# A change to a kernel

A Trainium2 kernel in raw Bass. Each change is traced through the code before it is run; then its result is given, and at the end why.

## The inputs

From the reference program:

~~~python
kernel_name = 'mk_dlrm_tower_d1_rec_r8_151c11'
~~~

The reference program's inputs, by name, type and shape:

~~~text
r_dense_t: float32 [512, 256]
ids: int32 [512, 26]
tbl_0: float32 [12500, 64]
tbl_1: float32 [1000, 64]
tbl_2: float32 [12500, 64]
tbl_3: float32 [1000, 64]
tbl_4: float32 [1000, 64]
tbl_5: float32 [125000, 64]
tbl_6: float32 [125000, 64]
tbl_7: float32 [12500, 64]
tbl_8: float32 [125000, 64]
tbl_9: float32 [12500, 64]
tbl_10: float32 [1000, 64]
tbl_11: float32 [1250, 64]
tbl_12: float32 [1000, 64]
tbl_13: float32 [12500, 64]
tbl_14: float32 [1250, 64]
tbl_15: float32 [1000, 64]
tbl_16: float32 [12500, 64]
tbl_17: float32 [1000, 64]
tbl_18: float32 [1250, 64]
tbl_19: float32 [1000, 64]
tbl_20: float32 [1000, 64]
tbl_21: float32 [1000, 64]
tbl_22: float32 [1000, 64]
tbl_23: float32 [12500, 64]
tbl_24: float32 [12500, 64]
tbl_25: float32 [1000, 64]
W_top1: float32 [768, 512]
b_top1: float32 [512]
W_top2: float32 [512, 256]
b_top2: float32 [256]
W_top3: float32 [256, 1]
L0_rec_Wd: float32 [128, 256]
L0_rec_gd: float32 [128]
L0_rec_bd: float32 [128]
L0_rec_Ws: float32 [128, 64]
L0_rec_gs: float32 [128]
L0_rec_bs: float32 [128]
L0_rec_Wsi: float32 [32, 26]
L0_rec_gsi: float32 [32]
L0_rec_bsi: float32 [32]
L0_rec_Wl: float32 [512, 528]
L0_rec_gl: float32 [512]
L0_rec_bl: float32 [512]
~~~

## The kernel

This version passes the check below. Parts that the changes do not touch are left out, as marked.

~~~python
from contextlib import ExitStack
import numpy as np
import concourse.bass as bass
from concourse import mybir
VOCAB = [12500, 1000, 12500, 1000, 1000, 125000, 125000, 12500, 125000, 12500, 1000, 1250, 1000,
         12500, 1250, 1000, 12500, 1000, 1250, 1000, 1000, 1000, 1000, 12500, 12500, 1000]
B, NF, D, E, PJ = 512, len(VOCAB), 64, 128, 32
DENSE, UO, USED, H1, H2 = 256, 512, 384, 512, 256
P = 128
NBLK = B // P
HALF = P // 2
NPAIR = HALF * NF // P
US = 512 // PJ
UNITS = HALF // US
NU = NBLK * UNITS
NCOL = PJ + 2
QG = PJ // 4
G8 = 8
NL = 5
ZA = 3 * QG * G8
ZF = NCOL * G8
SPAN = 6
EPS = 1e-5
COLS = [("lbq", NL), ("lgq", NL), ("lbp", NL), ("lgp", NL), ("lh", NL), ("bp", 1), ("gp", 1), ("bs", 1), ("gd", 1), ("bd", 1),
        ("gl", USED // P), ("bl", USED // P), ("b1", H1 // P), ("b2", H2 // P), ("w3", H2 // P)]
def chunk_samples(c):
    return (P * c) // NF, (P * c + P - 1) // NF
def last_pair(m):
    return (US * NF * (m + 1) - 1) // P
def unit_pairs(m):
    return range(last_pair(m - 1) + 1 if m else 0, last_pair(m) + 1)
def pairs_of_rows():
    k = np.arange(P)
    low = [8 * r for r in range(3)]
    p = np.where(k < 64, k // 2, np.where(k < 112, 8 + (k - 64) // 2, 16 + (k - 112) // 2))
    r = np.where(k < 64, 0, np.where(k < 112, 1, 2))
    q = np.array(low)[r][:, None] + 4 * (k % 2)[:, None] + np.arange(4)
    first = np.concatenate([np.repeat(p[:, None], 4, axis=1), (16 + k // 8)[:, None]], axis=1)
    second = np.concatenate([q, (24 + k % 8)[:, None]], axis=1)
    return first, second
def build(nc, tables, index, consts, small, ws_t, gs_row, wsi_rows, dense_t, wd_t, wl, wlx, w1, w2, out):
    F32, I32 = mybir.dt.float32, mybir.dt.int32
    ALU, ACT, AX = mybir.AluOpType, mybir.ActivationFunctionType, mybir.AxisListType
    with ExitStack() as ctx:
        def sb(name, shape, dt=F32):
            return ctx.enter_context(nc.sbuf_tensor(name, shape, dt))
        def sem(name):
            return ctx.enter_context(nc.semaphore(name))
        def bank(name):
            return ctx.enter_context(nc.psum_tensor(name, [P, 512], F32))
        zscr = nc.dram_tensor("zscr", (2, 4, UNITS, P, QG * G8), F32, kind="Internal").ap()
        zscr9 = nc.dram_tensor("zscr9", (2, UNITS, P, 2 * G8), F32, kind="Internal").ap()
# ... lines 53 to 59 left out
        dense_sb = sb("dense_sb", [P, DENSE // P, B])
# ... lines 61 to 63 left out
        w1_sb = sb("w1_sb", [P, (USED + DENSE) // P, H1])
# ... lines 65 to 68 left out
        col = {}
# ... lines 70 to 83 left out
        bias = sb("bias", [P, PJ])
# ... lines 85 to 94 left out
        w1g = sb("w1g", [P, USED // P, H1])
        b1p = sb("b1p", [P, H1 // P])
# ... lines 97 to 116 left out
        T = sb("T", [P, 2, 2, HALF, NCOL])
# ... lines 118 to 122 left out
        uss = sb("uss", [P, 1])
        usd = sb("usd", [P, 1])
        urs = sb("urs", [P, 1])
        un = sb("un", [P, USED])
        znT = sb("znT", [P, USED // P, P])
        h1 = sb("h1", [P, H1 // P, P])
        h2 = sb("h2", [P, H2 // P, P])
        ysb = sb("ysb", [1, B])
        pA = [bank("pA0"), bank("pA1")]
        pV = [bank("pV0"), bank("pV1")]
        pT = [bank("pT0"), bank("pT1")]
        pZ, pU = bank("pZ"), bank("pU")
        def upper_bank(k):
            return pA[0] if k == NBLK - 1 else pU
        def turn_bank(k):
            return {NBLK - 1: pA[1], NBLK - 2: pV[0]}.get(k, pU)
        def hidden_part(k, m):
            if k == NBLK - 1:
                return (pT[1], pV[1], pU, pZ)[m][:, 0:P]
            return (pT[0] if k == NBLK - 2 else pU)[:, P * m:P * (m + 1)]
        def hidden2_part(k, m):
            if k == NBLK - 1:
                return (pA[1], pT[0])[m][:, 0:P]
            return (pV[0] if k == NBLK - 2 else pU)[:, P * m:P * (m + 1)]
        def answer_bank(k):
            return {NBLK - 1: pA[0], NBLK - 2: pV[0]}.get(k, pU)
        ld_index, ld_const, ld_cols, ld_ws, ld_gs, ld_wsi = map(
            sem, ["ld_index", "ld_const", "ld_cols", "ld_ws", "ld_gs", "ld_wsi"])
        ld_dense, ld_wd, ld_wlx, ld_w1, ld_w2 = map(sem, ["ld_dense", "ld_wd", "ld_wlx", "ld_w1", "ld_w2"])
        ld_wl = [sem(f"ld_wl{i}") for i in range(NL)]
        idx_ready, fills_ready, wsc_ready, wsic_ready, wexp_ready = map(
            sem, ["idx_ready", "fills_ready", "wsc_ready", "wsic_ready", "wexp_ready"])
        wt_done, wt_sb, gm_done, gbd_ready = map(sem, ["wt_done", "wt_sb", "gm_done", "gbd_ready"])
        x_done, x_var, x_std, x_norm = map(sem, ["x_done", "x_var", "x_std", "x_norm"])
        xT_done, xT_sb, xsum_done, xsum_sb = map(sem, ["xT_done", "xT_sb", "xsum_done", "xsum_sb"])
        bias_done, bias_sb, beye_ready, wb_done, wb_sb, wrow_done, w9_ready, w_ready, wlm_sum, gg_ready, w9_sum, w9_mean, w9c_ready = map(
            sem, ["bias_done", "bias_sb", "beye_ready", "wb_done", "wb_sb", "wrow_done", "w9_ready", "w_ready", "wlm_sum", "gg_ready", "w9_sum", "w9_mean", "w9c_ready"])
        w1_ready, b1_done, b1_ready = map(sem, ["w1_ready", "b1_done", "b1_ready"])
        gathered = [sem(f"gathered{i}") for i in range(NU)]
        r_done, r_sb, g_done, e_mul, e_sum, e_var, e_std, e_rs, s_sb = map(
            sem, ["r_done", "r_sb", "g_done", "e_mul", "e_sum", "e_var", "e_std", "e_rs", "s_sb"])
        v_done, v_sb, y_done, t1_sb, t_sq, t_var, t_std, t_rs, t_sb, xcol_sb, xrow_sb = map(
            sem, ["v_done", "v_sb", "y_done", "t1_sb", "t_sq", "t_var", "t_std", "t_rs", "t_sb", "xcol_sb", "xrow_sb"])
        z_done, zs_sb, zr_sb = map(sem, ["z_done", "zs_sb", "zr_sb"])
        zw = [sem("zw0"), sem("zw1")]
        u_done, u_sq, u_std, u_rs, u_sb = map(sem, ["u_done", "u_sq", "u_std", "u_rs", "u_sb"])
        zT_done, zT_sb, h1_done, h1_sb, h2_done, h2_sb, o_done, o_sb, out_done = map(
            sem, ["zT_done", "zT_sb", "h1_done", "h1_sb", "h2_done", "h2_sb", "o_done", "o_sb", "out_done"])
        setup = sem("setup")
        block = ctx.enter_context(nc.Block())
        LAST = NBLK - 1
        U0, U1, MLP, TOP, ANS = UNITS + 3, UNITS + 4, UNITS + 5, UNITS + 6, UNITS + 7
        READS = 12
        def unit_rows(n):
            k, m = divmod(n, UNITS)
            pairs = unit_pairs(m)
            return NPAIR * k + pairs[0], len(pairs)
        def block_at(step, lag):
            k, m = divmod(step - lag, UNITS)
            return k if m == 0 and 0 <= k < LAST - 1 else None
        def tile_T(n):
            k, m = divmod(n, UNITS)
            return T[:, k % 2, :, US * m:US * (m + 1), :]
        def ahead(k):
            return UNITS - 2 if k == LAST else UNITS - 1
        def products(queue, k, units):
            a, z = 4 * units[0], 4 * (units[-1] + 1)
            for r, row, p, count in [(0, 0, 0, 64), (1, 64, 8, 48), (2, 112, 16, 16)]:
                src = zscr[k % 2, r].rearrange("m (s p) (h f) -> (p h) (m s) f", p=PJ, h=2)
                queue.dma_start(zr[row:row + count, a:z], src[2 * p:2 * p + count, a:z]).then_inc(zr_sb, 16)
        def singles(queue, k, units):
            a, z = 4 * units[0], 4 * (units[-1] + 1)
            src = zscr[k % 2, 3].rearrange("m (s p) (i g) -> (p i) (m s) g", p=PJ, g=G8)
            queue.dma_start(zr4[:, a:z], src[16 * QG:, a:z]).then_inc(zr_sb, 16)
            for r in range(2):
                src = zscr9[k % 2].rearrange("m (s p) (q g) -> q p (m s) g", p=PJ, q=2)
                queue.dma_start(z9[PJ * r:PJ * (r + 1), a:z], src[r][:, a:z]).then_inc(zr_sb, 16)
        @block.sync
        def _(sp):
            for dst, src, done in [(idx_in[:], index, ld_index), (ws_sb[:], ws_t, ld_ws), (const[:], consts, ld_const),
                                   (wsi_sb[:], wsi_rows, ld_wsi), (gs_sb[:], gs_row, ld_gs), (cols[:], small, ld_cols),
                                   (wd_sb[:], wd_t, ld_wd), (dense_sb[:], dense_t, ld_dense), (wlx_sb[:], wlx, ld_wlx)]:
                sp.dma_start(dst, src).then_inc(done, 16)
            for j in range(NL):
                if j % 2 == 0:
                    sp.wait_ge(r_done, 1 + j // 2)
                sp.dma_start(wl_sb[:, j, :], wl[:, j, :]).then_inc(ld_wl[j], 16)
            for c in range((USED + DENSE) // P):
                if c % 3 == 0:
                    sp.wait_ge(r_done, 4 + c // 3)
                first = P * c if P * c < USED else P * c + UO - USED
                sp.dma_start(w1_sb[:, c, :], w1[first:first + P, :]).then_inc(ld_w1, 16)
            sp.dma_start(w2_sb[:], w2.rearrange("(c p) n -> p c n", p=P)).then_inc(ld_w2, 16)
            for n in range(NU):
                k, m = divmod(n, UNITS)
                if m == 0 and k >= 2:
                    sp.wait_ge(zr_sb, 16 * READS * (k - 1))
                sp.wait_ge(zs_sb, n + 1)
                sp.dma_start(zscr[k % 2, :, m].rearrange("r p f -> p r f"),
                             zs[:, n % 2, 0:4 * QG * G8].rearrange("p (r f) -> p r f", r=4)).then_inc(zw[n % 2], 16)
                sp.dma_start(zscr9[k % 2, m], zs[:, n % 2, 4 * QG * G8:]).then_inc(zw[n % 2], 16)
                if m == ahead(k) - 1:
                    sp.wait_ge(zw[n % 2], 32 * (n // 2 + 1))
                    sp.wait_ge(zw[(n - 1) % 2], 32 * ((n - 1) // 2 + 1))
                    if k:
                        sp.wait_ge(u_done, k)
                    products(sp, k, range(0, m + 1))
                    singles(sp, k, range(0, m + 1))
                if m == UNITS - 1:
                    sp.wait_ge(zw[n % 2], 32 * (n // 2 + 1))
                    sp.wait_ge(zw[(n - 1) % 2], 32 * ((n - 1) // 2 + 1))
                    products(sp, k, range(ahead(k), UNITS))
                    if k < LAST:
                        singles(sp, k, range(ahead(k), UNITS))
            sp.wait_ge(o_sb, NBLK)
            sp.dma_start(out, ysb[:]).then_inc(out_done, 16)
            sp.wait_ge(out_done, 16)
        @block.gpsimd
        def _(pool):
            pool.wait_ge(idx_ready, 1)
            for n in range(NU):
                first, count = unit_rows(n)
                for j in range(first, first + count):
                    for h in range(2):
                        pool.indirect_dma_start(
                            out=rows[:, j, h * D:(h + 1) * D], out_offset=None, in_=tables,
                            in_offset=bass.IndirectOffsetOnAxis(ap=idx[:, 2 * j + h:2 * j + h + 1], axis=0),
                        ).then_inc(gathered[n], 16)
        @block.tensor
        def _(pe):
            mm = nc.tensor.matmul
            NK = (USED + DENSE) // P
            def transposes(n):
                first, count = unit_rows(n)
                if n >= 2:
                    pe.wait_ge(e_mul, n - 1)
                pe.wait_ge(gathered[n], 32 * count)
                for j in range(count):
                    got = nc.tensor.transpose(pA[n % 2][:, P * j:P * (j + 1)], rows[:, first + j, :], ident)
                got.then_inc(r_done, 1)
            def gram(n):
                _, count = unit_rows(n)
                pe.wait_ge(r_sb, n + 1)
                for j in range(count):
                    got = mm(pA[n % 2][:, P * j:P * (j + 1)], rowsT[:, n % 2, j, :], gbd[:], start=True, stop=True)
                got.then_inc(g_done, 1)
# ... lines 269 to 284 left out
            def embed(n):
                pe.wait_ge(v_sb, n + 1)
                for h in range(2):
                    if n:
                        pe.wait_ge(t1_sb, 2 * (n - 1) + h + 1)
                    mm(pT[h][:], wscg[D * h:D * (h + 1), :], vsb[D * h:D * (h + 1), n % 2, :],
                       start=True, stop=True).then_inc(y_done, 1)
            def interact(n):
                k = n // UNITS
                t = tile_T(n)
                pe.wait_ge(t_sb, 2 * (n + 1))
                pe.wait_ge(xcol_sb, k + 1)
                if n:
                    pe.wait_ge(zs_sb, n)
                for g in range(G8):
                    for s in range(4):
                        h, i = s // 2, 2 * g + s % 2
                        got = mm(pZ[PJ * s:PJ * (s + 1), NCOL * g:NCOL * (g + 1)], t[:, h, i, 0:PJ], t[:, h, i, :],
                                 start=True, stop=True)
                got.then_inc(z_done, 1)
            def upper(k, part):
                if part[0] == 0:
                    if k and k != LAST:
                        pe.wait_ge(o_sb, k)
                    pe.wait_ge(zr_sb, 16 * READS * (k + 1))
                    pe.wait_ge(xrow_sb, k + 1)
                    if k == 0:
                        pe.wait_ge(w_ready, NL)
                        pe.wait_ge(w9c_ready, 1)
                for j in part:
                    if j < 4:
                        mm(upper_bank(k)[:], zr[:].rearrange("p a (g j) -> p (a g) j", j=4)[:, :, j], wg[:, j, :],
                           start=j == 0, stop=False)
                    elif j == 4:
                        mm(upper_bank(k)[:], zr4[:].rearrange("p a g -> p (a g)"), wg[:, j, :], start=False, stop=False)
                    else:
                        mm(upper_bank(k)[:], z9[:].rearrange("p a g -> p (a g)"), w9c[:],
                           start=False, stop=True).then_inc(u_done, 1)
            def turn(k):
                pe.wait_ge(u_sb, k + 1)
                for c in range(USED // P):
                    got = nc.tensor.transpose(turn_bank(k)[:, P * c:P * (c + 1)], un[:, P * c:P * (c + 1)], ident)
                got.then_inc(zT_done, 1)
            def hidden1_dense(k):
                if k < LAST - 1:
                    pe.wait_ge(zT_sb, k + 1)
                else:
                    pe.wait_ge(t1_sb, 2 * NU)
                if k == LAST:
                    pe.wait_ge(zs_sb, NU)
                    pe.wait_ge(u_sb, LAST)
                if k == 0:
                    pe.wait_ge(w1_ready, 1)
                for c in range(USED // P, NK):
                    for m in range(H1 // P):
                        mm(hidden_part(k, m), w1_sb[:, c, P * m:P * (m + 1)], dense_sb[:, c - USED // P, P * k:P * (k + 1)],
                           start=c == USED // P and (m == 0 or k == LAST), stop=False, skip_group_check=True)
            def hidden1(k):
                pe.wait_ge(zT_sb, k + 1)
                if k == LAST:
                    for m in range(H1 // P):
                        for c in range(USED // P):
                            got = mm(hidden_part(k, m), w1g[:, c, P * m:P * (m + 1)], znT[:, c, :],
                                     start=False, stop=c == USED // P - 1, skip_group_check=True)
                        got.then_inc(h1_done, 1)
                else:
                    for c in range(USED // P):
                        for m in range(H1 // P):
                            got = mm(hidden_part(k, m), w1g[:, c, P * m:P * (m + 1)], znT[:, c, :],
                                     start=False, stop=c == USED // P - 1, skip_group_check=True)
                            if c == USED // P - 1:
                                got.then_inc(h1_done, 1)
            def hidden2(k):
                if k == 0:
                    pe.wait_ge(ld_w2, 16)
                for m in range(H2 // P):
                    for c in range(H1 // P):
                        if m == 0 and (c == 0 or k == LAST):
                            pe.wait_ge(h1_sb, H1 // P * k + (c + 1 if k == LAST else H1 // P))
                        got = mm(hidden2_part(k, m), w2_sb[:, c, P * m:P * (m + 1)], h1[:, c, :],
                                 start=c == 0, stop=c == H1 // P - 1)
                    got.then_inc(h2_done, 1)
            def answer(k):
                for c in range(H2 // P):
                    if c == 0 or k == LAST:
                        pe.wait_ge(h2_sb, H2 // P * k + (c + 1 if k == LAST else H2 // P))
                    got = mm(answer_bank(k)[0:1, 0:P], col["w3"][:, c:c + 1], h2[:, c, :], start=c == 0, stop=c == H2 // P - 1)
                got.then_inc(o_done, 1)
            def x_turned():
                pe.wait_ge(x_norm, 1)
                pe.wait_ge(bias_sb, 1)
                for b in range(NBLK):
                    got = nc.tensor.transpose(pZ[:, P * b:P * (b + 1)], xn[:, b, :], ident)
                got.then_inc(xT_done, 1)
            def x_sums():
                pe.wait_ge(xT_sb, 1)
                mm(pU[64:65, :], ones[:, 0:1], xT[:], start=True, stop=True).then_inc(xsum_done, 1)
            def s_rows(part):
                if part[0] == 0:
                    pe.wait_ge(beye_ready, 1)
                    pe.wait_ge(xsum_sb, 1)
                for j in part:
                    pe.wait_ge(ld_wl[j], 16)
                    got = mm(pU[32:64, :], beye[:, 1, j, :], wl_sb[:, j, :], start=j == 0, stop=j == NL - 1)
                if part[-1] == NL - 1:
                    got.then_inc(wb_done, 1)
            def single_rows():
                pe.wait_ge(ld_wlx, 16)
                pe.wait_ge(wb_sb, 1)
                mm(pU[64:65, :], col["bp"][0:32, :], wlx_sb[:], start=True, stop=True)
                mm(pU[96:97, :], bp64[32:64, :], wbraw[32:64, :], start=True, stop=True).then_inc(wrow_done, 1)
            def hidden_bias():
                pe.wait_ge(ld_w1, 16 * NK)
                pe.wait_ge(w9_ready, 1)
                for m in range(H1 // P):
                    for c in range(USED // P):
                        got = mm(pU[:, m:m + 1], w1_sb[:, c, P * m:P * (m + 1)], col["bl"][:, c:c + 1],
                                 start=c == 0, stop=c == USED // P - 1)
                got.then_inc(b1_done, 1)
            pe.wait_ge(ld_const, 16)
            pe.wait_ge(wsc_ready, 1)
            nc.tensor.transpose(pA[0][:, 0:P], wsc[:], ident).then_inc(wt_done, 1)
            pe.wait_ge(wsic_ready, 1)
            pe.wait_ge(fills_ready, 1)
            mm(pZ[:, 0:PJ], ones[0:NF, :], wsic[0:NF, 0, :], start=True, stop=True).then_inc(bias_done, 1)
            pe.wait_ge(wt_sb, 1)
            mm(pA[1][:, 0:D], wsce[:], wsce[:, 0:D], start=True, stop=True).then_inc(gm_done, 1)
            pe.wait_ge(ld_dense, 16)
            pe.wait_ge(ld_wd, 16)
# ... lines 414 to 419 left out
            for n in range(NU + 1):
                if n < NU:
                    transposes(n)
                if n:
                    if n == 1:
                        pe.wait_ge(wexp_ready, 1)
                    mix(n - 1)
                if n < NU:
                    gram(n)
                if n == 0:
                    x_turned()
                if n == NU:
                    upper(LAST - 1, [2])
                if n:
                    embed(n - 1)
                if n == 0:
                    x_sums()
                if (k := block_at(n, MLP)) is not None:
                    turn(k)
                if (k := block_at(n, ANS)) is not None:
                    answer(k)
                if n >= 2:
                    interact(n - 2)
                if n == 3:
                    s_rows(range(0, 3))
                if n == 4:
                    s_rows(range(3, NL))
                if n == 5:
                    single_rows()
                if n == 6:
                    hidden_bias()
                if (k := block_at(n, TOP)) is not None:
                    hidden2(k)
                if (k := block_at(n, U0)) is not None:
                    upper(k, [0, 1, 2])
                if (k := block_at(n, U1)) is not None:
                    upper(k, [3, 4, 5])
                if (k := block_at(n, MLP)) is not None:
                    hidden1_dense(k)
                    hidden1(k)
                if n == NU - 1:
                    upper(LAST - 1, [0, 1])
                if n == NU:
                    upper(LAST - 1, [3, 4, 5])
            interact(NU - 1)
            hidden1_dense(LAST - 1)
            turn(LAST - 1)
            hidden1_dense(LAST)
            hidden1(LAST - 1)
            upper(LAST, range(0, NL + 1))
            hidden2(LAST - 1)
            turn(LAST)
            answer(LAST - 1)
            hidden1(LAST)
            hidden2(LAST)
            answer(LAST)
        @block.scalar
        def _(act):
            a = nc.scalar
            def turned_rows(n):
                _, count = unit_rows(n)
                if n >= 2:
                    act.wait_ge(g_done, n - 1)
                act.wait_ge(r_done, n + 1)
                a.copy(rowsT[:, n % 2, 0:count, :],
                       pA[n % 2][:, 0:P * count].rearrange("p (j r) -> p j r", r=P)).then_inc(r_sb, 1)
            def row_deviation(n):
                _, count = unit_rows(n)
                act.wait_ge(e_var, n + 1)
                a.activation(esd[:, 0:2 * count], evar[:, 1, 0:2 * count], ACT.Sqrt, bias=eps[:], scale=1.0).then_inc(e_std, 1)
            def mixed(n):
                if n >= 2:
                    act.wait_ge(y_done, 2 * (n - 1))
                act.wait_ge(v_done, n + 1)
                a.copy(vsb[:, n % 2, :], pV[n % 2][:]).then_inc(v_sb, 1)
            def squares(n):
                for h in range(2):
                    act.wait_ge(t1_sb, 2 * n + h + 1)
                    a.activation(t2[:, h], t1[:, n % 2, h], ACT.Square).then_inc(t_sq, 1)
            def deviations(n):
                for h in range(2):
                    act.wait_ge(t_var, 2 * n + h + 1)
                    a.activation(tsd[:, h], tss[:, h], ACT.Sqrt, bias=eps[:], scale=1.0 / PJ).then_inc(t_std, 1)
            def interactions(n):
                act.wait_ge(z_done, n + 1)
                if n >= 2:
                    act.wait_ge(zw[n % 2], 32 * (n // 2))
                got = pZ[:, 0:ZF].rearrange("p (g q) -> p g q", q=NCOL)
                a.copy(zs[:, n % 2, 0:ZA].rearrange("p (r g j) -> p g r j", g=G8, j=4),
                       got[:, :, 0:3 * QG].rearrange("p g (r j) -> p g r j", j=4))
                a.copy(zs[:, n % 2, ZA:].rearrange("p (q g) -> p g q", g=G8), got[:, :, 3 * QG:]).then_inc(zs_sb, 1)
            def x_columns(k):
                if k >= 2:
                    act.wait_ge(z_done, UNITS * (k - 1))
                for h in range(2):
                    src = xT[:, P * k:P * (k + 1)].rearrange("e (m h b g) -> e h m g b", m=UNITS, h=2, b=2)[:, h]
                    got = a.copy(T[:, k % 2, h, :, PJ].rearrange("e (m g b) -> e m g b", m=UNITS, b=2), src)
                got.then_inc(xcol_sb, 1)
            def x_row(k):
                if k:
                    act.wait_ge(u_done, k)
                a.copy(z9[64:65].rearrange("p a g -> p (a g)"), xsum[64:65, P * k:P * (k + 1)]).then_inc(xrow_sb, 1)
            def upper_norm(k):
                act.wait_ge(u_done, k + 1)
                a.activation(ujunk[:], upper_bank(k)[:], ACT.Square, accum_out=uss[:]).then_inc(u_sq, 1)
                act.wait_ge(u_sq, k + 1)
                a.activation(usd[:], uss[:], ACT.Sqrt, bias=eps[:], scale=1.0 / UO).then_inc(u_std, 1)
            def upper_scaled(k):
                act.wait_ge(u_rs, k + 1)
                if k:
                    act.wait_ge(zT_done, k)
                a.activation(un[:], upper_bank(k)[:, 0:USED], ACT.Copy, scale=urs[:]).then_inc(u_sb, 1)
            def upper_turned(k):
                act.wait_ge(zT_done, k + 1)
                if k:
                    act.wait_ge(h1_done, H1 // P * k)
                a.copy(znT[:], turn_bank(k)[:, 0:USED].rearrange("p (c n) -> p c n", n=P)).then_inc(zT_sb, 1)
            def relu1(k):
                if k == 0:
                    act.wait_ge(b1_ready, 1)
                for m in range(H1 // P):
                    if m == 0 or k == LAST:
                        act.wait_ge(h1_done, H1 // P * k + (m + 1 if k == LAST else H1 // P))
                    a.activation(h1[:, m, :], hidden_part(k, m), ACT.Relu, bias=b1p[:, m:m + 1]).then_inc(h1_sb, 1)
            def relu2(k):
                for m in range(H2 // P):
                    if m == 0 or k == LAST:
                        act.wait_ge(h2_done, H2 // P * k + (m + 1 if k == LAST else H2 // P))
                    a.activation(h2[:, m, :], hidden2_part(k, m), ACT.Relu, bias=col["b2"][:, m:m + 1]).then_inc(h2_sb, 1)
            def answered(k):
                act.wait_ge(o_done, k + 1)
                a.copy(ysb[0:1, P * k:P * (k + 1)], answer_bank(k)[0:1, 0:P]).then_inc(o_sb, 1)
            def weight_sums(part):
                for j in part:
                    act.wait_ge(ld_wl[j], 16)
                    if j >= 2:
                        act.wait_ge(wlm_sum, j - 1)
                    a.activation(wljunk[:, j % 2, :], wl_sb[:, j, :], ACT.Copy, accum_out=wlm[:, j:j + 1]).then_inc(wlm_sum, 1)
            def centred_weights(part):
                act.wait_ge(gg_ready, 1)
                for j in part:
                    a.activation(wg[:, j, :], wl_sb[:, j, :], ACT.Identity, bias=gg[:, 2, j:j + 1],
                                 scale=gg[:, 1, j:j + 1]).then_inc(w_ready, 1)
            def centred_rows():
                act.wait_ge(w9_ready, 1)
                act.wait_ge(wlm_sum, NL)
                a.activation(wljunk[:, 0, :], w9[:], ACT.Copy, accum_out=w9m[:, 0:1]).then_inc(w9_sum, 1)
                act.wait_ge(w9_sum, 1)
                a.activation(w9m[:, 1:2], w9m[:, 0:1], ACT.Copy, scale=-1.0 / UO).then_inc(w9_mean, 1)
                act.wait_ge(w9_mean, 1)
                a.activation(w9c[:], w9[:], ACT.Identity, bias=w9m[:, 1:2], scale=1.0).then_inc(w9c_ready, 1)
            act.wait_ge(fills_ready, 1)
            a.activation(esd[:, 0:1], eps[:], ACT.Sqrt)
            act.wait_ge(wt_done, 1)
            a.copy(wsce[:], pA[0][:, 0:P]).then_inc(wt_sb, 1)
            act.wait_ge(x_var, 1)
            a.activation(xsd[:], xmv[:, :, 1], ACT.Sqrt, bias=eps[:], scale=1.0).then_inc(x_std, 1)
            act.wait_ge(ld_cols, 16)
            for n in range(NU + 1):
                if n < NU:
                    turned_rows(n)
                if n == 0:
                    act.wait_ge(xT_done, 1)
                    a.activation(xT[:], pZ[:], ACT.Identity, bias=col["bd"], scale=col["gd"]).then_inc(xT_sb, 1)
                    act.wait_ge(xT_sb, 1)
                if n == UNITS * (n // UNITS) + 1 and n < NU:
                    x_columns(n // UNITS)
                if n:
                    mixed(n - 1)
                if (k := block_at(n, MLP)) is not None:
                    upper_scaled(k)
                if (k := block_at(n, TOP)) is not None:
                    relu1(k)
                if (k := block_at(n, ANS)) is not None:
                    relu2(k)
                if n < NU:
                    row_deviation(n)
                if n == 0:
                    act.wait_ge(xsum_done, 1)
                    a.copy(xsum[64:65, :], pU[64:65, :]).then_inc(xsum_sb, 1)
                    act.wait_ge(xsum_sb, 1)
                if n:
                    squares(n - 1)
                if (k := block_at(n, MLP)) is not None:
                    upper_turned(k)
                if (k := block_at(n, ANS)) is not None:
                    answered(k)
                if n >= 2:
                    interactions(n - 2)
                if n in (1, 2, 3):
                    weight_sums(range(2 * n - 2, min(2 * n, NL)))
                if n in (5, 6):
                    centred_weights(range(3 * n - 15, min(3 * n - 12, NL)))
                if n == 6:
                    centred_rows()
                if (k := block_at(n, U0)) is not None:
                    x_row(k)
                if n == NU - 1:
                    x_row(LAST - 1)
                if n:
                    deviations(n - 1)
                if (k := block_at(n, U1)) is not None:
                    upper_norm(k)
            upper_norm(LAST - 1)
            upper_scaled(LAST - 1)
            interactions(NU - 1)
            x_row(LAST)
            upper_turned(LAST - 1)
            act.wait_ge(zw[(NU - 1) % 2], 32 * ((NU - 1) // 2 + 1))
            act.wait_ge(zw[NU % 2], 32 * ((NU - 2) // 2 + 1))
            singles(act, LAST, range(ahead(LAST), UNITS))
            relu1(LAST - 1)
# ... lines 632 to 640 left out
        def _(dve):
            v = nc.vector
            n_setup = [0]
            def then(ins):
                n_setup[0] += 1
                ins.then_inc(setup, 1)
                dve.wait_ge(setup, n_setup[0])
            def row_variance(n):
                first, count = unit_rows(n)
                dve.wait_ge(g_done, n + 1)
                v.tensor_tensor(prod[:, 0:count, :], pA[n % 2][:, 0:P * count].rearrange("p (j r) -> p j r", r=P),
                                rows[:, first:first + count, :], ALU.mult).then_inc(e_mul, 1)
                dve.wait_ge(e_mul, n + 1)
                v.tensor_reduce(out=evar[:, 0, 0:2 * count], in_=prod[:, 0:count, :].rearrange("p j (h d) -> p (j h) d", d=D),
                                op=ALU.add, axis=AX.X).then_inc(e_sum, 1)
                dve.wait_ge(e_sum, n + 1)
                v.tensor_scalar(evar[:, 1, 0:2 * count], evar[:, 0, 0:2 * count], 0.0, None, ALU.max).then_inc(e_var, 1)
            def scaled_rows(n):
                first, count = unit_rows(n)
                dve.wait_ge(e_std, n + 1)
                v.reciprocal(ers[:, 0:2 * count], esd[:, 0:2 * count]).then_inc(e_rs, 1)
                dve.wait_ge(e_rs, n + 1)
                if n >= 2:
                    dve.wait_ge(v_done, n - 1)
                v.tensor_tensor(srow[:, n % 2, 0:count, :].rearrange("p j (h d) -> p (j h) d", d=D),
                                rows[:, first:first + count, :].rearrange("p j (h d) -> p (j h) d", d=D),
                                ers[:, 0:2 * count].unsqueeze(2).to_broadcast([P, 2 * count, D]), ALU.mult).then_inc(s_sb, 1)
            def biased(n):
                if n >= 2:
                    dve.wait_ge(t_sb, 2 * (n - 1))
                for h in range(2):
                    dve.wait_ge(y_done, 2 * n + h + 1)
                    v.tensor_tensor(t1[:, n % 2, h], pT[h][:].rearrange("p (a b) -> p a b", b=PJ),
                                    bias[:].unsqueeze(1).to_broadcast([P, US, PJ]), ALU.add).then_inc(t1_sb, 1)
            def variances(n):
                for h in range(2):
                    dve.wait_ge(t_sq, 2 * n + h + 1)
                    v.tensor_reduce(out=tss[:, h], in_=t2[:, h], op=ALU.add, axis=AX.X).then_inc(t_var, 1)
            def normalised(n):
                if n >= 2 * UNITS:
                    dve.wait_ge(z_done, n - 2 * UNITS + 1)
                for h in range(2):
                    dve.wait_ge(t_std, 2 * n + h + 1)
                    v.reciprocal(trs[:, h], tsd[:, h]).then_inc(t_rs, 1)
                    dve.wait_ge(t_rs, 2 * n + h + 1)
                    v.tensor_tensor(tile_T(n)[:, h, :, 0:PJ], t1[:, n % 2, h],
                                    trs[:, h].unsqueeze(2).to_broadcast([P, US, PJ]), ALU.mult).then_inc(t_sb, 1)
            def upper_inverse(k):
                dve.wait_ge(u_std, k + 1)
                v.reciprocal(urs[:], usd[:]).then_inc(u_rs, 1)
            def columns():
                dve.wait_ge(ld_cols, 16)
                dve.wait_ge(bias_done, 1)
                v.tensor_scalar(bias[:], pZ[:, 0:PJ], col["bs"], None, ALU.mult).then_inc(bias_sb, 1)
                for j in range(NL):
                    got = v.tensor_scalar(beye[:, 0, j, :], picks[:, 0, j, :], col["lbq"][:, j:j + 1], None, ALU.mult)
# ... lines 697 to 703 left out
                v.tensor_scalar(bp64[:], col["bp"], float(E) / 2, None, ALU.mult)
            def s_rows():
                dve.wait_ge(wb_done, 1)
                v.tensor_copy(wbraw[32:64, :], pU[32:64, :]).then_inc(wb_sb, 1)
                v.tensor_scalar(w9[32:64, :], pU[32:64, :], col["gp"][32:64, :], None, ALU.mult)
                dve.wait_ge(ld_wlx, 16)
                v.tensor_scalar(w9[0:32, :], wlx_sb[:], col["gp"][0:32, :], None, ALU.mult)
            def weight_means():
                dve.wait_ge(wlm_sum, NL)
                v.scalar_tensor_tensor(out=gg[:, 2, :], in0=wlm[:], scalar=-1.0 / UO, in1=gg[:, 1, :],
                                       op0=ALU.mult, op1=ALU.mult).then_inc(gg_ready, 1)
            def single_rows():
                dve.wait_ge(wrow_done, 1)
                v.tensor_copy(w9[64:65, :], pU[64:65, :])
                v.tensor_copy(w9[96:97, :], pU[96:97, :]).then_inc(w9_ready, 1)
            def hidden_weights():
                dve.wait_ge(ld_w1, 16 * ((USED + DENSE) // P))
                for c in range(USED // P):
                    got = v.tensor_scalar(w1g[:, c, :], w1_sb[:, c, :], col["gl"][:, c:c + 1], None, ALU.mult)
                got.then_inc(w1_ready, 1)
            def hidden_bias():
                dve.wait_ge(b1_done, 1)
                v.tensor_tensor(b1p[:], pU[:, 0:H1 // P], col["b1"], ALU.add).then_inc(b1_ready, 1)
            v.memset(eps[:], EPS)
            v.memset(ones[:], 1.0).then_inc(fills_ready, 1)
            dve.wait_ge(ld_index, 16)
            v.tensor_tensor(idx[:], idx_in[:, 0, :], idx_in[:, 1, :], ALU.add).then_inc(idx_ready, 1)
            dve.wait_ge(ld_ws, 16)
            then(v.tensor_reduce(out=wsm[:, 0:1], in_=ws_sb[:], op=ALU.add, axis=AX.X))
            then(v.tensor_scalar(wsm[:, 1:2], wsm[:, 0:1], 1.0 / E, None, ALU.mult))
            n_setup[0] += 1
# ... lines 735 to 769 left out
            for b in range(NBLK):
                got = v.tensor_scalar(xn[:, b, :], pU[:, E * b:E * (b + 1)], xmv[:, b, 0:1], xrs[:, b:b + 1],
                                      ALU.subtract, ALU.mult)
            got.then_inc(x_norm, 1)
            for n in range(NU + 1):
                if n < NU:
                    row_variance(n)
                if (k := block_at(n, MLP)) is not None:
                    upper_inverse(k)
                if n:
                    biased(n - 1)
                if n < NU:
                    scaled_rows(n)
                if n:
                    variances(n - 1)
                    normalised(n - 1)
                if n == 4:
                    weight_means()
                    s_rows()
                if n == 5:
                    single_rows()
                if n == 6:
                    hidden_weights()
                    hidden_bias()
            upper_inverse(LAST - 1)
            upper_inverse(LAST)
def layout(inputs):
    a = {k: np.asarray(v) for k, v in inputs.items()}
    tables = np.concatenate([a[f"tbl_{f}"] for f in range(NF)], axis=0)
    first_row = np.concatenate([[0], np.cumsum(VOCAB)[:-1]]).astype(np.int32)
    r = np.arange(P * NPAIR)
    t, n = r // NF, r % NF
    half = np.arange(2)[:, None]
    sample = 2 * US * (t // US) + G8 * (2 * half + t % 2) + t % US // 2
    ids = a["ids"].reshape(NBLK, P, NF)[:, sample, n[None, :]].reshape(NBLK, 2, NPAIR, P)
    ids = ids.transpose(3, 0, 2, 1).reshape(P, NBLK * NPAIR * 2)
    offs = np.broadcast_to(first_row[n].reshape(NPAIR, P).T[:, None, :, None],
                           (P, NBLK, NPAIR, 2)).reshape(P, NBLK * NPAIR * 2)
    index = np.stack([ids, offs], axis=1).astype(np.int32)
    mask = np.zeros((P, NPAIR, SPAN), np.float32)
    for c in range(NPAIR):
        for p in range(P):
            mask[p, c, (P * c + p) // NF - chunk_samples(c)[0]] = 1.0
    lp, lq = pairs_of_rows()
    across = (lp // QG != lq // QG).astype(np.float32)
    picks = np.stack([np.eye(PJ, dtype=np.float32)[lp], np.eye(PJ, dtype=np.float32)[lq] * across[:, :, None]], axis=1)
    consts = np.concatenate([np.eye(P, dtype=np.float32), mask.reshape(P, -1), picks.reshape(P, -1)], axis=1)
    gsi, bsi = a["L0_rec_gsi"], a["L0_rec_bsi"]
    parts = {
        "lbq": bsi[lq], "lgq": gsi[lq], "lbp": bsi[lp], "lgp": gsi[lp], "lh": 0.5 + 0.5 * across,
        "bp": np.tile(bsi, 4)[:, None], "gp": np.tile(gsi, 4)[:, None],
        "bs": a["L0_rec_bs"][:, None],
        "gd": a["L0_rec_gd"][:, None], "bd": a["L0_rec_bd"][:, None],
        "gl": a["L0_rec_gl"][:USED].reshape(-1, P).T, "bl": a["L0_rec_bl"][:USED].reshape(-1, P).T,
        "b1": a["b_top1"].reshape(-1, P).T, "b2": a["b_top2"].reshape(-1, P).T,
        "w3": a["W_top3"].reshape(-1, P).T,
    }
    small = np.concatenate([parts[name] for name, _ in COLS], axis=1)
    ws_t = np.tile(a["L0_rec_Ws"].T, (2, 1))
    gs_row = np.broadcast_to(a["L0_rec_gs"][None, :], (P, E))
    wsi_rows = a["L0_rec_Wsi"].T[n].reshape(NPAIR, P, PJ).transpose(1, 0, 2)
    dense_t = a["r_dense_t"].T.reshape(DENSE // P, P, B).transpose(1, 0, 2)
    wd_t = a["L0_rec_Wd"].T.reshape(DENSE // P, P, E).transpose(1, 0, 2)
    pair = np.full((PJ, PJ), PJ * (PJ + 1) // 2)
    for p in range(PJ):
        for q in range(p):
            pair[p, q] = pair[q, p] = (p + 1) * p // 2 + q + 1
    wl_t = np.concatenate([a["L0_rec_Wl"].T, np.zeros((1, UO), np.float32)], axis=0)
    wl = wl_t[pair[lp, lq]]
    wlx = wl_t[[(p + 1) * p // 2 for p in range(PJ)]]
    return {"tables": tables, "index": index, "consts": consts, "small": small, "ws_t": ws_t, "gs_row": gs_row,
            "wsi_rows": wsi_rows, "dense_t": dense_t, "wd_t": wd_t, "wl": wl, "wlx": wlx,
            "w1": a["W_top1"], "w2": a["W_top2"]}
def kernel(**inputs):
# ... lines 844 to 847 left out
    for name, a in layout(inputs).items():
        a = np.ascontiguousarray(a)
        arrays[f"in_{name}"] = a
        args.append(nc.dram_tensor(f"in_{name}", a.shape, mybir.dt.from_np(a.dtype), kind="ExternalInput").ap())
    out = nc.dram_tensor("out_y", (B, 1), mybir.dt.float32, kind="ExternalOutput").ap()
# ... lines 853 to 855 left out
~~~

## The check

Each version is built for the chip and then run in the instruction-level simulator with its race detector on. The run must end, and the outputs must be finite and agree with the reference within bounds. A version can fail by a data race, a semaphore race, a deadlock, NaN or inf, wrong values, a read of memory that it has not written, or a refusal by the build. The simulator fills memory that was never written with NaN and refuses most reads of bytes that still belong to an earlier tile.

## Change 1, to the kernel above

~~~diff
--- before.py
+++ after.py
@@ -126,6 +126,9 @@
         un = sb("un", [P, USED])
         znT = sb("znT", [P, USED // P, P])
         h1 = sb("h1", [P, H1 // P, P])
+        hd = sb("hd", [P, NBLK - 1, H1])
+        hs = sb("hs", [P, H1])
+        b1d = sb("b1d", [P, H1 // P])
         h2 = sb("h2", [P, H2 // P, P])
         ysb = sb("ysb", [1, B])
         pA = [bank("pA0"), bank("pA1")]
@@ -157,7 +160,8 @@
         xT_done, xT_sb, xsum_done, xsum_sb = map(sem, ["xT_done", "xT_sb", "xsum_done", "xsum_sb"])
         bias_done, bias_sb, beye_ready, wb_done, wb_sb, wrow_done, w9_ready, w_ready, wlm_sum, gg_ready, w9_sum, w9_mean, w9c_ready = map(
             sem, ["bias_done", "bias_sb", "beye_ready", "wb_done", "wb_sb", "wrow_done", "w9_ready", "w_ready", "wlm_sum", "gg_ready", "w9_sum", "w9_mean", "w9c_ready"])
-        w1_ready, b1_done, b1_ready = map(sem, ["w1_ready", "b1_done", "b1_ready"])
+        w1_ready, b1_done, b1_sb, b1_ready, hd_done, hd_sb, hs_sb = map(
+            sem, ["w1_ready", "b1_done", "b1_sb", "b1_ready", "hd_done", "hd_sb", "hs_sb"])
         gathered = [sem(f"gathered{i}") for i in range(NU)]
         r_done, r_sb, g_done, e_mul, e_sum, e_var, e_std, e_rs, s_sb = map(
             sem, ["r_done", "r_sb", "g_done", "e_mul", "e_sum", "e_var", "e_std", "e_rs", "s_sb"])
@@ -204,12 +208,12 @@
                                    (wd_sb[:], wd_t, ld_wd), (dense_sb[:], dense_t, ld_dense), (wlx_sb[:], wlx, ld_wlx)]:
                 sp.dma_start(dst, src).then_inc(done, 16)
             for j in range(NL):
-                if j % 2 == 0:
-                    sp.wait_ge(r_done, 1 + j // 2)
+                if j % 3 == 0:
+                    sp.wait_ge(r_done, 1 + j // 3)
                 sp.dma_start(wl_sb[:, j, :], wl[:, j, :]).then_inc(ld_wl[j], 16)
             for c in range((USED + DENSE) // P):
                 if c % 3 == 0:
-                    sp.wait_ge(r_done, 4 + c // 3)
+                    sp.wait_ge(r_done, 3 + c // 3)
                 first = P * c if P * c < USED else P * c + UO - USED
                 sp.dma_start(w1_sb[:, c, :], w1[first:first + P, :]).then_inc(ld_w1, 16)
             sp.dma_start(w2_sb[:], w2.rearrange("(c p) n -> p c n", p=P)).then_inc(ld_w2, 16)
@@ -309,6 +313,7 @@
                     pe.wait_ge(zr_sb, 16 * READS * (k + 1))
                     pe.wait_ge(xrow_sb, k + 1)
                     if k == 0:
+                        pe.wait_ge(hd_sb, NBLK - 1)
                         pe.wait_ge(w_ready, NL)
                         pe.wait_ge(w9c_ready, 1)
                 for j in part:
@@ -325,35 +330,37 @@
                 for c in range(USED // P):
                     got = nc.tensor.transpose(turn_bank(k)[:, P * c:P * (c + 1)], un[:, P * c:P * (c + 1)], ident)
                 got.then_inc(zT_done, 1)
-            def hidden1_dense(k):
-                if k < LAST - 1:
-                    pe.wait_ge(zT_sb, k + 1)
+            def dense_part(k):
+                if k == 0:
+                    pe.wait_ge(ld_w1, 16 * NK)
+                    pe.wait_ge(w9_ready, 1)
                 else:
-                    pe.wait_ge(t1_sb, 2 * NU)
-                if k == LAST:
-                    pe.wait_ge(zs_sb, NU)
-                    pe.wait_ge(u_sb, LAST)
+                    pe.wait_ge(hd_sb, k)
+                for m in range(H1 // P):
+                    for c in range(USED // P, NK):
+                        got = mm(pU[:, P * m:P * (m + 1)], w1_sb[:, c, P * m:P * (m + 1)],
+                                 dense_sb[:, c - USED // P, P * k:P * (k + 1)], start=c == USED // P, stop=c == NK - 1)
+                got.then_inc(hd_done, 1)
+            def dense_last():
+                pe.wait_ge(t1_sb, 2 * NU)
+                pe.wait_ge(zs_sb, NU)
+                pe.wait_ge(u_sb, LAST)
+                for m in range(H1 // P):
+                    for c in range(USED // P, NK):
+                        mm(hidden_part(LAST, m), w1_sb[:, c, P * m:P * (m + 1)],
+                           dense_sb[:, c - USED // P, P * LAST:P * (LAST + 1)],
+                           start=c == USED // P, stop=False, skip_group_check=True)
+            def hidden1(k):
+                pe.wait_ge(zT_sb, k + 1)
                 if k == 0:
                     pe.wait_ge(w1_ready, 1)
-                for c in range(USED // P, NK):
-                    for m in range(H1 // P):
-                        mm(hidden_part(k, m), w1_sb[:, c, P * m:P * (m + 1)], dense_sb[:, c - USED // P, P * k:P * (k + 1)],
-                           start=c == USED // P and (m == 0 or k == LAST), stop=False, skip_group_check=True)
-            def hidden1(k):
-                pe.wait_ge(zT_sb, k + 1)
-                if k == LAST:
-                    for m in range(H1 // P):
-                        for c in range(USED // P):
-                            got = mm(hidden_part(k, m), w1g[:, c, P * m:P * (m + 1)], znT[:, c, :],
-                                     start=False, stop=c == USED // P - 1, skip_group_check=True)
-                        got.then_inc(h1_done, 1)
-                else:
+                if k == LAST - 1:
+                    pe.wait_ge(t1_sb, 2 * NU)
+                for m in range(H1 // P):
                     for c in range(USED // P):
-                        for m in range(H1 // P):
-                            got = mm(hidden_part(k, m), w1g[:, c, P * m:P * (m + 1)], znT[:, c, :],
-                                     start=False, stop=c == USED // P - 1, skip_group_check=True)
-                            if c == USED // P - 1:
-                                got.then_inc(h1_done, 1)
+                        got = mm(hidden_part(k, m), w1g[:, c, P * m:P * (m + 1)], znT[:, c, :],
+                                 start=c == 0 and k != LAST, stop=c == USED // P - 1, skip_group_check=k == LAST)
+                    got.then_inc(h1_done, 1)
             def hidden2(k):
                 if k == 0:
                     pe.wait_ge(ld_w2, 16)
@@ -395,10 +402,9 @@
                 mm(pU[96:97, :], bp64[32:64, :], wbraw[32:64, :], start=True, stop=True).then_inc(wrow_done, 1)
             def hidden_bias():
                 pe.wait_ge(ld_w1, 16 * NK)
-                pe.wait_ge(w9_ready, 1)
                 for m in range(H1 // P):
                     for c in range(USED // P):
-                        got = mm(pU[:, m:m + 1], w1_sb[:, c, P * m:P * (m + 1)], col["bl"][:, c:c + 1],
+                        got = mm(pZ[:, ZF + m:ZF + m + 1], w1_sb[:, c, P * m:P * (m + 1)], col["bl"][:, c:c + 1],
                                  start=c == 0, stop=c == USED // P - 1)
                 got.then_inc(b1_done, 1)
             pe.wait_ge(ld_const, 16)
@@ -428,6 +434,8 @@
                     gram(n)
                 if n == 0:
                     x_turned()
+                if n == 7:
+                    dense_part(2)
                 if n == NU:
                     upper(LAST - 1, [2])
                 if n:
@@ -438,16 +446,21 @@
                     turn(k)
                 if (k := block_at(n, ANS)) is not None:
                     answer(k)
+                if n == 5:
+                    pe.wait_ge(zs_sb, n - 2)
+                    hidden_bias()
                 if n >= 2:
                     interact(n - 2)
+                if n == 2:
+                    s_rows(range(0, 3))
                 if n == 3:
-                    s_rows(range(0, 3))
+                    s_rows(range(3, NL))
                 if n == 4:
-                    s_rows(range(3, NL))
+                    single_rows()
                 if n == 5:
-                    single_rows()
+                    dense_part(0)
                 if n == 6:
-                    hidden_bias()
+                    dense_part(1)
                 if (k := block_at(n, TOP)) is not None:
                     hidden2(k)
                 if (k := block_at(n, U0)) is not None:
@@ -455,16 +468,14 @@
                 if (k := block_at(n, U1)) is not None:
                     upper(k, [3, 4, 5])
                 if (k := block_at(n, MLP)) is not None:
-                    hidden1_dense(k)
                     hidden1(k)
                 if n == NU - 1:
                     upper(LAST - 1, [0, 1])
                 if n == NU:
                     upper(LAST - 1, [3, 4, 5])
             interact(NU - 1)
-            hidden1_dense(LAST - 1)
             turn(LAST - 1)
-            hidden1_dense(LAST)
+            dense_last()
             hidden1(LAST - 1)
             upper(LAST, range(0, NL + 1))
             hidden2(LAST - 1)
@@ -534,13 +545,23 @@
                 if k:
                     act.wait_ge(h1_done, H1 // P * k)
                 a.copy(znT[:], turn_bank(k)[:, 0:USED].rearrange("p (c n) -> p c n", n=P)).then_inc(zT_sb, 1)
+            def dense_kept(k):
+                act.wait_ge(hd_done, k + 1)
+                a.copy(hd[:, k, :], pU[:]).then_inc(hd_sb, 1)
+            def bias_kept():
+                act.wait_ge(b1_done, 1)
+                a.copy(b1d[:], pZ[:, ZF:ZF + H1 // P]).then_inc(b1_sb, 1)
             def relu1(k):
                 if k == 0:
                     act.wait_ge(b1_ready, 1)
                 for m in range(H1 // P):
-                    if m == 0 or k == LAST:
-                        act.wait_ge(h1_done, H1 // P * k + (m + 1 if k == LAST else H1 // P))
-                    a.activation(h1[:, m, :], hidden_part(k, m), ACT.Relu, bias=b1p[:, m:m + 1]).then_inc(h1_sb, 1)
+                    if k == LAST:
+                        act.wait_ge(h1_done, H1 // P * k + m + 1)
+                        got = hidden_part(k, m)
+                    else:
+                        act.wait_ge(hs_sb, k + 1)
+                        got = hs[:, P * m:P * (m + 1)]
+                    a.activation(h1[:, m, :], got, ACT.Relu, bias=b1p[:, m:m + 1]).then_inc(h1_sb, 1)
             def relu2(k):
                 for m in range(H2 // P):
                     if m == 0 or k == LAST:
@@ -586,6 +607,8 @@
                     x_columns(n // UNITS)
                 if n:
                     mixed(n - 1)
+                if n in (6, 7):
+                    dense_kept(n - 6)
                 if (k := block_at(n, MLP)) is not None:
                     upper_scaled(k)
                 if (k := block_at(n, TOP)) is not None:
@@ -604,17 +627,21 @@
                     upper_turned(k)
                 if (k := block_at(n, ANS)) is not None:
                     answered(k)
+                if n == 5:
+                    bias_kept()
                 if n >= 2:
                     interactions(n - 2)
-                if n in (1, 2, 3):
-                    weight_sums(range(2 * n - 2, min(2 * n, NL)))
-                if n in (5, 6):
-                    centred_weights(range(3 * n - 15, min(3 * n - 12, NL)))
-                if n == 6:
+                if n in (1, 2):
+                    weight_sums(range(3 * n - 3, min(3 * n, NL)))
+                if n in (4, 5):
+                    centred_weights(range(3 * n - 12, min(3 * n - 9, NL)))
+                if n == 5:
                     centred_rows()
-                if (k := block_at(n, U0)) is not None:
+                if n == 7:
+                    dense_kept(2)
+                if (k := block_at(n, U0 - 1)) is not None:
                     x_row(k)
-                if n == NU - 1:
+                if n == NU - 2:
                     x_row(LAST - 1)
                 if n:
                     deviations(n - 1)
@@ -722,8 +749,14 @@
                     got = v.tensor_scalar(w1g[:, c, :], w1_sb[:, c, :], col["gl"][:, c:c + 1], None, ALU.mult)
                 got.then_inc(w1_ready, 1)
             def hidden_bias():
-                dve.wait_ge(b1_done, 1)
-                v.tensor_tensor(b1p[:], pU[:, 0:H1 // P], col["b1"], ALU.add).then_inc(b1_ready, 1)
+                dve.wait_ge(b1_sb, 1)
+                v.tensor_tensor(b1p[:], b1d[:], col["b1"], ALU.add).then_inc(b1_ready, 1)
+            def hidden_sum(k):
+                dve.wait_ge(h1_done, H1 // P * (k + 1))
+                if k:
+                    dve.wait_ge(h1_sb, H1 // P * k)
+                src = pT[0][:] if k == LAST - 1 else pU[:]
+                v.tensor_tensor(hs[:], src, hd[:, k, :], ALU.add).then_inc(hs_sb, 1)
             v.memset(eps[:], EPS)
             v.memset(ones[:], 1.0).then_inc(fills_ready, 1)
             dve.wait_ge(ld_index, 16)
@@ -776,6 +809,8 @@
                     row_variance(n)
                 if (k := block_at(n, MLP)) is not None:
                     upper_inverse(k)
+                if (k := block_at(n, TOP)) is not None:
+                    hidden_sum(k)
                 if n:
                     biased(n - 1)
                 if n < NU:
@@ -783,15 +818,17 @@
                 if n:
                     variances(n - 1)
                     normalised(n - 1)
-                if n == 4:
+                if n == 3:
                     weight_means()
                     s_rows()
+                if n == 4:
+                    single_rows()
                 if n == 5:
-                    single_rows()
+                    hidden_weights()
                 if n == 6:
-                    hidden_weights()
                     hidden_bias()
             upper_inverse(LAST - 1)
+            hidden_sum(LAST - 1)
             upper_inverse(LAST)
 def layout(inputs):
     a = {k: np.asarray(v) for k, v in inputs.items()}
~~~

### Trace

1. Hunks in order.
- SBUF: adds `hd` [128,3,512], `hs` [128,512], `b1d` [128,4].
- Semaphores: adds `b1_sb`, `hd_done`, `hd_sb`, `hs_sb`.
- SP: `wl` pieces gated at `r_done` 1 and 2, `w1` pieces at 3 and 4.
- PE `upper(0)`: extra wait `hd_sb` 3.
- PE: `hidden1_dense` is replaced by `dense_part` (pU, blocks 0..2) and `dense_last` (pT[1], pV[1], pU, pZ); `hidden1` starts its own groups for k < 3.
- PE `hidden_bias`: now writes `pZ[:, ZF+m]`, its `w9_ready` wait removed.
- PE schedule: `s_rows` at n=2,3, `single_rows` at 4, `hidden_bias` and `dense_part(0)` at 5, `dense_part(1)` at 6, `dense_part(2)` at 7.
- ACT: `dense_kept`, `bias_kept`, `relu1` reading `hs`; weight sums, centring and `x_row` come earlier.
- DVE: `hidden_bias` reads `b1d`, new `hidden_sum`, earlier steps.

2. Constants. UNITS=4, NU=16, LAST=3, H1//P=4, ZF=34*8=272. So MLP=9, TOP=10, ANS=11, U0=7, U1=8. `block_at` gives k=0 and 1 only: U0 at n=7,11; MLP at 9,13; TOP at 10,14; U0-1 at 6,10. `pZ[:, 272:276]` lies inside the 512-column bank. The growth of 6144+2048+16 bytes per partition is small beside the visible buffers.

3. Are the earlier weight steps fed in time? ACT sums j=0..2 at n=1 and 3,4 at n=2; `ld_wl[3..4]` need `r_done` 2, reached by PE `transposes(1)`. DVE at n=3 waits `wlm_sum` 5, then `wb_done` from PE n=3. PE n=3 needs `t_sb` 4 for `interact(1)`, from DVE n=2. `single_rows` on PE n=4 waits `wb_sb` from DVE n=3, and DVE n=4 waits `wrow_done`. ACT n=4,5 takes ranges 0..2 and 3..4 after `gg_ready`, and `centred_rows` at n=5 waits `w9_ready` from DVE n=4. No cycle appears. `s_rows` on PE still has its `beye_ready` and `xsum_sb` waits at n=2.

4. pU chain. `dense_part(0)` waits `ld_w1` 80 and `w9_ready`, which follows DVE's last pU read. At ACT n=6, `dense_kept(0)` raises `hd_sb` to 1, which `dense_part(1)` awaits on PE n=6. At ACT n=7, `dense_kept(1)` runs after `mixed(6)`, which needs PE `mix(6)`, issued before `dense_part(2)`. Then `dense_part(2)` waits `hd_sb` 2, and `dense_kept(2)` comes after `interactions(5)`. `upper(0)` waits `hd_sb` 3. The pU chain is closed by these waits.

5. `hidden_sum` and `hs`. `hidden1(0)` on PE n=9 gives `h1_done` 4; DVE n=10 reads pU and `hd[:, 0, :]`, one PSUM and one SBUF input, which is legal. `hd` was written before `hd_sb` 3, which PE awaited in `upper(0)` ahead of `hidden1(0)`, so DVE is ordered transitively through `h1_done`. `relu1` waits `hs_sb` k+1; `hidden2(0)` waits `h1_sb` 4, after the pU read. For k=1, `hidden_sum` waits `h1_sb` 4 before overwriting `hs`; for k=2 it waits 8 and reads pT[0], which is `hidden_part(2, m)`. DVE at n=10 passes `row_variance(10)` on `g_done` 11, issued by PE before `hidden2(0)`. No deadlock.

6. Do the new starts damage partial sums? The Trainium skill's page on PSUM says a first matmul clears bits over the whole bank for the quadrants written, not data. In `hidden1` and `dense_part`, m is outer and c inner, so each group ends before the next start. `dense_last` uses four different banks, and `hidden1(3)` adds with `start=False` into bits still set. This holds.

7. Tail. PE runs `turn(2)`, `dense_last`, `hidden1(2)`, `upper(3)`. `dense_last` waits `t1_sb` 32, `zs_sb` 16 and `u_sb` 3, covering pT[1], pZ and pU; pV[1] follows through `v_sb` and `y_done`. ACT reaches `upper_turned(2)` before `relu1(2)`, and DVE has `hidden_sum(2)` before `upper_inverse(3)`. `h1_done` 12 needs only `zT_sb` 3. No cycle. `x_row(1)` at ACT n=10 waits `u_done` 1 from PE n=8, and `x_row(2)` at n=14 waits `u_done` 2 from PE n=12.

8. pZ at n=5. PE issues `pe.wait_ge(zs_sb, n - 2)`, so `zs_sb` 3: ACT has read the result of `interact(2)`. Then `hidden_bias` writes columns 272..275 on all 128 partitions and raises `b1_done` to 1. The next PE instructions are `interact(3)`, which writes `pZ[PJ*s:PJ*(s+1), 0:272]`, all four quadrants. ACT at n=5 runs `act.wait_ge(b1_done, 1)` and then `a.copy(b1d[:], pZ[:, ZF:ZF + H1 // P])`. Does anything hold `interact(3)` until that copy is done?

9. The waits of `interact(3)` are `t_sb` 8, `xcol_sb` 1 and `zs_sb` 3. `t_sb` 8 comes from `normalised(3)` on DVE n=4, fed by ACT `deviations(3)` at n=4, before ACT's n=5 work. `xcol_sb` 1 dates from n=1, and `zs_sb` 3 was already awaited. None follows `bias_kept`. `b1_sb` is awaited only by DVE.

10. The other direction: does ACT wait until `interact(3)` is over? `bias_kept` stands before `interactions(3)`, whose `z_done` 4 is the first wait for those matmuls. `b1_done` is raised by the last matmul of `hidden_bias`, issued before them. So PE writes and an ACT read of the same bank and quadrants are unordered both ways. `interact(4)`, through `zs_sb` 4, lies behind the copy.

11. Does the column split save it? Columns 272..275 and 0..271 share no bytes, so the values would be right. The Trainium skill's page on PSUM says a PE write and a ScalarE read in one bank and quadrant collide even at disjoint columns, with an error and mostly wrong reads, and that guarding is by bank × quadrant. The kernel's own LAST block gives each `hidden_part` its own bank while ACT reads piecewise, which fits that rule. The timing is close too: 64 matmuls of `interact(3)` follow `hidden_bias` directly, while ACT wakes on `b1_done`.

12. Forecast. Weight order, pU, `hs`, accumulation flags and the tail trace cleanly. The fault met first is the pZ bank, written by `interact(3)` while `bias_kept` reads it, unordered on every schedule; it should be reported as a PSUM bank conflict. The remaining doubt is whether the detector compares banks or only bytes, since by bytes nothing overlaps.

Verdict before the run: it fails with a data race (chance of passing: 27 in 100).

### Result

The version failed with a data race.

~~~text
PsumBankConflict: PSUM bank conflict (core 0): Activation READ(pZ) and the earlier PE WRITE(pZ) both use PSUM bank 6, partitions 0-31, and nothing orders them: the earlier instruction is PE instruction #236 and engine Activation is only synchronized with PE instructions through #223.
Prior Instruction I-817 :  PE Matmult out=[dt.float32@pZ_set+102:[[512, 32], [1, 34]]] in=[dt.float32@T_set+1836:[[8704, 128], [1, 34]], dt.float32@T_set+1836:[[8704, 128], [1, 32]]] start_tensor_calc=True stop_tensor_calc=True tile_size=(128, 32) tile_position=(0, 0) 
Current Instruction I-1837 : ACT TensorCopy wait:S[b1_done]>=1 out=[dt.float32@b1d_set:[[4, 128], [1, 4]]] in=[dt.float32@pZ_set+272:[[512, 128], [1, 4]]]  update:S[b1_sb]++1
~~~

## Trying a fix

Steps 8 to 10 found this fault. `PE instruction #236` is a matmul of `interact(3)` into `pZ`, bank 6; the ACT `TensorCopy` at `pZ_set+272` is `bias_kept`. Its `b1_done` wait orders it only through #223, so `interact(3)` needs a wait for `b1_sb`.

~~~diff
--- before.py
+++ after.py
@@ -450,4 +450,5 @@
                     pe.wait_ge(zs_sb, n - 2)
                     hidden_bias()
+                    pe.wait_ge(b1_sb, 1)
                 if n >= 2:
                     interact(n - 2)
~~~

`interact(3)` now starts after the ACT copy has finished, so the two uses of `pZ` are ordered. The new wait could deadlock only if ACT needed later PE work before `bias_kept`; at n=5 it needs `transposes(5)`, `mix(4)`, `gram(5)` and `embed(4)`, all issued earlier. The other new bank reuses, of `pU` and `pT[0]`, have waits in the printed lines. A hidden fault in those or in left-out lines remains the main risk. Chance of passing: 88 in 100.

The patched version passed the check.

The run confirms that the wait for `b1_sb` removes the reported pair; the patched version was not run on a chip. It cures the fault: `b1_sb` is raised only by the copy, so the matmuls of `interact(3)` start after it. The overlap of the copy with `interact(3)` is given up. The try's "needs a wait for `b1_sb`" is too strict, since that wait is only one sufficient order. The copy could instead wait for `z_done` 4, if it stays ahead of the copy in `interactions(3)` that raises `zs_sb` to 4 and so lets `interact(4)` write `pZ`.

## Why change 1 failed

What decides the case is that two engines on one PSUM bank and quadrant need an order in either direction, disjoint columns or not. The rule is on the Trainium skill's page on PSUM, and the checker applies it too.

Before the change, `hidden_bias` wrote `pU`, and the next PE write there, `upper(0)`, awaited `xrow_sb` 1. `x_row(0)` stood behind `row_deviation(7)`, whose `e_var` 8 came after DVE's read of `pU`. On a chip the unpatched version could end with a collision error and a wrong `b1d` if the two overlap in time (not run).

The trace in hindsight. The forecast was right, and by the real cause: steps 8 to 10 decided it.

False details:
- Step 4, "DVE's last pU read": `hidden_sum(0)` and `hidden_sum(1)` read pU later.
- Step 7, "`h1_done` 12 needs only `zT_sb` 3": `hidden1(2)` also waits `t1_sb` 32, and stands behind `dense_last`'s waits for `zs_sb` 16 and `u_sb` 3.
- Step 11, "64 matmuls of `interact(3)`": G8 times 4 is 32.

Step 7's "No cycle" also rested on left-out lines, the rest of ACT's tail; the patched version ran to its end. The result settles the doubt in step 12: the checker compares banks, with partitions, and disjoint columns do not excuse the pair.

To carry over. When a result is moved into spare columns of a PSUM bank that other matmuls keep writing, check that its reader is ordered against the writes on both sides of it, by bank and quadrant and not by column.
